# A change to a kernel

A Trainium2 kernel in Tile for eight cores. Each change is traced through the code before it is run; then its result is given, and at the end why.

## The inputs

From the reference program:

~~~python
kernel_name = 'mk_macaron_d1_jaxref_r4_a2a419'
~~~

The reference program's inputs, by name, type and shape, before any split over the cores:

~~~text
L0_attn_x: bfloat16 [4, 2048, 256]
L0_attn_Wq: bfloat16 [256, 256]
L0_attn_bq: bfloat16 [256]
L0_attn_Wk: bfloat16 [256, 256]
L0_attn_bk: bfloat16 [256]
L0_attn_Wv: bfloat16 [256, 256]
L0_attn_bv: bfloat16 [256]
L0_attn_Wo: bfloat16 [256, 256]
L0_attn_bo: bfloat16 [256]
L0_ffn_router_w: bfloat16 [256, 8]
L0_ffn_w1: bfloat16 [256, 1024]
L0_ffn_b1: bfloat16 [1024]
L0_ffn_w2: bfloat16 [1024, 256]
L0_ffn_b2: bfloat16 [256]
~~~

## The kernel

This version passes the check below. Parts that the changes do not touch are left out, as marked.

~~~python
import numpy as np
import ml_dtypes
import concourse.bass as bass
import concourse.tile as tile
from concourse import mybir
from concourse.libnrt import PhysicalAddress, logical_to_physical_core_id
from concourse.kernels.custom_comms.operand import get_peer_info
ACT = mybir.ActivationFunctionType
ALU = mybir.AluOpType
AX = mybir.AxisListType
F32 = mybir.dt.float32
BF = mybir.dt.bfloat16
ET = mybir.EngineType
P = 128
D = 256
NH = 16
NT = 8
CT = 4
CW = CT * P
NF = 8
BLOCKS = ((0, 2), (2, 2), (4, 1), (5, 1), (6, 1), (7, 1))
SCALE = 0.25
EPS = 1e-5
GC0 = 0.7978845608028654
GC1 = 0.044715
HOLD = 1.001
PE_COLS = 1550
ACT_COLS = 400
SHIFT = 20.0
TINY = 1e-36
SUM_MIN = 1e-30
SUM_MAX = 1e33
def input_shard_spec():
    return {"L0_attn_x": (("core_a", "core_b"), "hbm", None)}
def _constants():
    half = 8
    inv = 1.0 / 10000.0 ** (np.arange(half, dtype=np.float32) / half)
    ang = np.outer(np.arange(2048, dtype=np.float32), inv)
    ang = np.concatenate([ang, ang], axis=-1)
    cs = np.concatenate([np.cos(ang), np.sin(ang)], axis=-1).astype(np.float32)
    table = np.zeros((8, 4, 32, 1024), np.float32)
    for r in range(8):
        own = cs[(r % 2) * 1024 : (r % 2 + 1) * 1024]
        own = own.reshape(P, NT, 32).transpose(2, 1, 0).reshape(32, 1024)
        table[r] = own
    ident = np.eye(P, dtype=np.float32).astype(ml_dtypes.bfloat16)
    fold = np.zeros((P, P), np.float32)
    for p in range(P):
        for m in range(P):
            if p // 32 == m // 32 and p % 16 == m % 16:
                fold[p, m] = 1.0
    fold = fold.astype(ml_dtypes.bfloat16)
    sel = np.zeros((P, 68), np.float32)
    for j in range(4):
        for d in range(16):
            sel[32 * j + d, 16 * j + d] = 1.0
        sel[32 * j + 16, 64 + j] = 1.0
    spread = np.zeros((P, 3, P), np.float32)
    for m in range(P):
        spread[32 * (m // 32) + 16, 0, m] = 1.0
        if m % 32 < 16:
            for b in range(2):
                spread[64 * b + 16 * (m // 32) + m % 32, 1 + b, m] = 1.0
    spread = spread.reshape(P, 3 * P).astype(ml_dtypes.bfloat16)
    return table.reshape(1024, 1024), np.concatenate([ident, fold, sel.astype(ml_dtypes.bfloat16)], axis=1), spread
def _route(arm, dst_rank):
    rank = arm.logical % 8
    base = arm.logical - rank
    phys = logical_to_physical_core_id(base + dst_rank, arm.pa.node_id)
    info = get_peer_info(arm.pa, PhysicalAddress.from_phys(phys, node_id=arm.pa.node_id))
    return info.peer_pid, info.peer_routing_id, info.peer_dma_mask
def kernel(tc, ins, outs):
    nc = tc.nc
    table_np, mats_np, spread_np = _constants()
    d_table = nc.inline_tensor(table_np, name="rope_table")
    d_spread = nc.inline_tensor(spread_np, name="spread_bf")
    d_mats = nc.inline_tensor(mats_np, name="mats_bf")
    pid = nc.sync.partition_id()
    x_in = ins["L0_attn_x"][0].rearrange("(p n) d -> p n d", n=NT)
    out_view = outs[0].rearrange("b (h p n) d -> (b h) p n d", h=2, n=NT)
    import contextlib
    with contextlib.ExitStack() as es:
        cp = es.enter_context(tc.sbuf_pool(name="const", bufs=1))
        wp = es.enter_context(tc.sbuf_pool(name="work", bufs=2))
        ptp = es.enter_context(tc.sbuf_pool(name="pt", bufs=4))
        ps_a = es.enter_context(tc.psum_pool(name="ps_a", bufs=1))
        ps_m = es.enter_context(tc.psum_pool(name="ps_m", bufs=1))
        def ctile(shape, dt, name):
            return cp.tile(shape, dt, name=name, tag=name)
        def pmisc(shape, dt, name):
            return ps_m.tile(shape, dt, name=name, tag="misc")
        def pacc(shape, dt, name):
            return ps_a.tile(shape, dt, name=name, tag="acc")
        def pbig(shape, dt, name):
            return ps_s[-1].tile(shape, dt, name=name, tag="s")
        ps_s = []
        xp = [ctile([P, CT, D], BF, f"x{c}") for c in range(2)]
        wraw = {k: ctile([P, 2, D], BF, f"raw{k}") for k in ("Wk", "Wq", "Wv", "Wo")}
        mats = ctile([P, 2 * P + 68], BF, "mats")
        ident, fold, sel = mats[:, 0:P], mats[:, P : 2 * P], mats[:, 2 * P :]
        w1 = ctile([P, 2, 1024], BF, "w1")
        w2 = ctile([P, NF, D], BF, "w2")
        b1r = ctile([NF, P], BF, "b1r")
        blk = ctile([NF, NF, P], BF, "blk")
        rw = ctile([P, 2, 8], BF, "rw")
        rope = ctile([P, 1024], F32, "rope")
        rows = ctile([1, 5, D], BF, "rows")
        def wview(k):
            return ins[k].rearrange("(c p) f -> p c f", p=P)
        nc.sync.dma_start(out=xp[0][:, 0:2, :], in_=x_in[:, 0:2, :])
        nc.scalar.dma_start(out=xp[0][:, 2:4, :], in_=x_in[:, 2:4, :])
        nc.sync.dma_start(out=mats[:], in_=d_mats[:, :])
        nc.scalar.dma_start(out=wraw["Wk"][:], in_=wview("L0_attn_Wk"))
        nc.sync.dma_start(out=wraw["Wq"][:], in_=wview("L0_attn_Wq"))
        nc.scalar.dma_start(out=w1[:], in_=wview("L0_ffn_w1"))
        nc.sync.dma_start(out=b1r[:], in_=ins["L0_ffn_b1"][:].rearrange("(t p) -> t p", p=P))
        nc.sync.dma_start(out=rw[:], in_=wview("L0_ffn_router_w"))
        nc.sync.dma_start(out=wraw["Wv"][:], in_=wview("L0_attn_Wv"))
        nc.sync.dma_start(out=wraw["Wo"][:], in_=wview("L0_attn_Wo"))
        nc.sync.dma_start(out=xp[1][:], in_=x_in[:, CT:, :])
        nc.sync.dma_start(out=w2[:], in_=wview("L0_ffn_w2"))
        nc.sync.dma_start(out=rope[:], in_=d_table[bass.ds(pid * P, P), :])
        spread = ctile([P, 3, P], BF, "spread")
        nc.sync.dma_start(out=spread[:], in_=d_spread[:, :].rearrange("p (k m) -> p k m", k=3))
        for i, k in enumerate(["L0_ffn_b2", "L0_attn_bq", "L0_attn_bk", "L0_attn_bv", "L0_attn_bo"]):
            nc.gpsimd.dma_start(out=rows[0:1, i, :], in_=ins[k][:].unsqueeze(0))
        warm = ctile([P, CW], BF, "warm")
        nc.vector.memset(warm[:], 0.0)
        ones = ctile([1, CW], BF, "ones")
        nc.vector.memset(ones[:], 1.0)
        nhalf = ctile([P, CT], F32, "nhalf")
        nc.gpsimd.memset(nhalf[:], -0.5)
        va = [ctile([P, CT, NH, 32], BF, f"va{c}") for c in range(4)]
        kT = [ctile([P, 4, CW], BF, f"kT{c}") for c in range(4)]
        qT = [ctile([P, 4, CW], BF, f"qT{c}") for c in range(2)]
        b1 = ctile([P, NF], F32, "b1")
        wT = {}
        bqk = {k: ctile([P, 4], F32, f"P{k}") for k in ("bq", "bk")}
        bvb = ctile([P, D], F32, "bvb")
        x1 = [ctile([P, CT, D], F32, f"x1_{c}") for c in range(2)]
        x2 = ctile([P, NT, D], F32, "x2")
        part = [ctile([P, CW], F32, f"part{g}") for g in range(4)]
        early = ctile([P, 16 * (NT - 1) + 3 * P], F32, "early")
        recs = early[:, : 16 * (NT - 1)].rearrange("p (g t j) -> p g t j", g=4, j=4)
        rect = ctile([P, 6], F32, "rect")
        recl = ctile([P, 4], BF, "recl")
        recb = ctile([P, P], F32, "recb")
        tiny = ctile([1, 4], BF, "tiny")
        nc.gpsimd.memset(tiny[:], TINY)
        woP = ctile([P, 4, D], BF, "woP")
        lim = ctile([P, 4], F32, "lim")
        onec = ctile([P, 1], F32, "onec")
        nc.gpsimd.memset(onec[:], 1.0)
        okc = ctile([1, 1], F32, "okc")
        oks = ctile([1, 8, 1], F32, "oks")
        bad = ctile([1, 1], mybir.dt.int32, "bad")
        euler = ctile([P, 1, 8], F32, "euler")
        nc.gpsimd.memset(euler[:], float(np.e))
        def ln_pair_stats(src, a, b, mv, st, tag, stats=True):
            r = wp.tile([P, 2], F32, name=f"rs{tag}{a}", tag="rs", bufs=6)
            for t in range(a, b) if stats else ():
                nc.vector.bn_stats(st[:, t, :], src[:, t, :])
            for t in range(a, b):
                nc.vector.bn_aggr(mv[:, t, :], st[:, t, :])
            (nc.vector if b - a == 1 else nc.gpsimd).tensor_scalar(r[:, : b - a], mv[:, a:b, 1], EPS, None, op0=ALU.add)
            nc.gpsimd.tensor_tensor(r[:, : b - a], r[:, : b - a], nhalf[:, : b - a], op=ALU.pow)
            return r
        def ln_pair_norm(src, dst, a, b, mv, r):
            for t in range(a, b):
                nc.vector.tensor_scalar(dst[:, t, :], src[:, t, :], mv[:, t, 0:1], r[:, t - a : t - a + 1],
                                  op0=ALU.subtract, op1=ALU.mult)
        def early_sums():
            nc.vector.tensor_reduce(rect[:, 4:5], early[:], axis=AX.X, op=ALU.min)
            nc.vector.tensor_reduce(rect[:, 5:6], early[:], axis=AX.X, op=ALU.max)
        def safe_sums():
            nc.vector.tensor_copy(rect[:, 0:4], recl[:])
            nc.vector.tensor_reduce(lim[:, 0:1], rect[:], axis=AX.X, op=ALU.min)
            nc.vector.tensor_reduce(lim[:, 1:2], rect[:], axis=AX.X, op=ALU.max)
            nc.vector.tensor_scalar(lim[:, 2:3], lim[:, 0:1], 1.0 / SUM_MAX, None, op0=ALU.is_ge)
            nc.vector.scalar_tensor_tensor(lim[:, 3:4], lim[:, 1:2], 1.0 / SUM_MIN, lim[:, 2:3],
                                           op0=ALU.is_le, op1=ALU.mult)
        def ln_gen(src, dst, n, tag, before=None, between=None):
            st = wp.tile([P, CT, 6], F32, name=f"st{tag}", tag="st")
            mv = wp.tile([P, CT, 2], F32, name=f"mv{tag}", tag="mv")
# ... lines 185 to 197 left out
        def layernorm(*args, **kw):
            run(ln_gen(*args, **kw))
        work = [0]
        def mm(out, lhsT, rhs, **kw):
            work[0] += rhs.free_size() * rhs.partition_size() // P
            nc.tensor.matmul(out, lhsT=lhsT, rhs=rhs, **kw)
        def tr(out, src, idn):
            work[0] += P
            nc.tensor.transpose(out, src, idn)
        def transpose_gen(src, n, tag, out, pool=None, copy=None):
            w = n * P
            dst = wp.tile([P, 2, w], BF, name=f"tT{tag}", tag=f"tT{n}")
            ps = (pool or pmisc)([P, 2, w], BF, f"tp{tag}")
            for t in range(n):
                if t == 2:
                    yield HOLD
                for c in range(2):
                    tr(ps[:, c, t * P : (t + 1) * P], src[:, t, c * P : (c + 1) * P], ident)
            (copy or nc.vector.tensor_copy)(dst[:], ps[:])
            out.append(dst)
            yield 99
        def transposed(*args, **kw):
            out = []
            run(transpose_gen(*args, out, **kw))
            return out[0]
        def router_mm(xnT, n, tag, lp):
            for t in range(n):
                for c in range(2):
                    mm(lp[:, t, :], lhsT=xnT[:, c, t * P : (t + 1) * P], rhs=rw[:, c, :],
                       start=(c == 0), stop=(c == 1))
            top = wp.tile([P, CT, 8], F32, name=f"rt{tag}", tag="rt")
            d = wp.tile([P, CT, 2], F32, name=f"rd{tag}", tag="rd")
            for t in range(n):
                nc.vector.max(top[:, t, :], lp[:, t, :])
            nc.vector.tensor_tensor(d[:, :n], top[:, :n, 0:2], top[:, :n, 0:1].to_broadcast([P, n, 2]), op=ALU.subtract)
            nc.gpsimd.tensor_tensor(d[:, :n], euler[:, :, 0:2].to_broadcast([P, n, 2]), d[:, :n], op=ALU.pow)
            return d
        def router_w(d, n, tag):
            z = wp.tile([P, CT, 1], F32, name=f"rz{tag}", tag="rz")
            w = wp.tile([P, CT, 1], F32, name=f"rw{tag}", tag="rwt", bufs=4)
            nc.vector.tensor_tensor(z[:, :n], d[:, :n, 0:1], d[:, :n, 1:2], op=ALU.add)
            nc.vector.reciprocal(z[:, :n], z[:, :n])
            nc.vector.scalar_tensor_tensor(d[:, :n], d[:, :n], 0.5, z[:, :n].to_broadcast([P, n, 2]),
                                           op0=ALU.mult, op1=ALU.mult)
            nc.vector.tensor_tensor(w[:, :n], d[:, :n, 0:1], d[:, :n, 1:2], op=ALU.add)
            return w
        def router_last(xnT, lp):
            top = wp.tile([P, 8], F32, name="toplast", tag="toplast", bufs=1)
            d = wp.tile([P, 4], F32, name="dlast", tag="dlast", bufs=1)
            for c in range(2):
                mm(lp[:, 0, :], lhsT=xnT[:, c, :], rhs=rw[:, c, :], start=(c == 0), stop=(c == 1))
            nc.vector.max(top[:], lp[:, 0, :])
            nc.vector.tensor_scalar(d[:, 0:2], top[:, 0:2], top[:, 0:1], None, op0=ALU.subtract)
            nc.gpsimd.tensor_tensor(d[:, 0:2], euler[:, 0, 0:2], d[:, 0:2], op=ALU.pow)
            return d
        def router_last_w(d):
            nc.vector.tensor_scalar(d[:, 2:3], d[:, 0:1], d[:, 1:2], 2.0, op0=ALU.add, op1=ALU.mult)
            nc.vector.reciprocal(d[:, 2:3], d[:, 2:3])
            nc.vector.tensor_scalar(d[:, 3:4], d[:, 1:2], d[:, 2:3], None, op0=ALU.mult)
            w = wp.tile([P, CT, 1], F32, name="wlast", tag="rwt", bufs=4)
            nc.vector.scalar_tensor_tensor(w[:, 0, :], d[:, 0:1], d[:, 2:3], d[:, 3:4], op0=ALU.mult, op1=ALU.add)
            return w
        def ffn2_mm(ps, hT, t):
            mm(ps, lhsT=ones[:, :P], rhs=rows[0:1, 0, :], start=True, stop=False)
            for f in range(NF):
                mm(ps, lhsT=hT[:, f, t * P : (t + 1) * P], rhs=w2[:, f, :], start=False, stop=(f == NF - 1))
                if f % 2 == 1 and f < NF - 1:
                    yield HOLD
        def run(gen):
            for _ in gen:
                pass
        def hidden_direct(xnT, tag, after):
            hT = wp.tile([P, NF, CW], BF, name=f"hT{tag}", tag="hT4", bufs=2)
            for f in range(NF):
                ps = pbig([P, CW], F32, f"hp{tag}{f}")
                for c in range(2):
                    nc.tensor.matmul(ps[:], lhsT=w1[:, c, f * P : (f + 1) * P], rhs=xnT[:, c, :],
                                     start=(c == 0), stop=(c == 1))
                nc.scalar.activation(hT[:, f, :], ps[:], ACT.Gelu_apprx_tanh, bias=b1[:, f : f + 1])
                after(f)
            return hT
        def hidden_last(xnT, tag):
            hT = wp.tile([P, NF, P], BF, name=f"hT{tag}", tag="hT1", bufs=1)
            for a in range(2):
                ps = hidden_bias[a]
                for f in range(4):
                    for c in range(2):
                        mm(ps[:, f, :], lhsT=w1[:, c, (4 * a + f) * P : (4 * a + f + 1) * P], rhs=xnT[:, c, :],
                           start=False, stop=(c == 1 and f == 3))
                nc.scalar.activation(hT[:, 4 * a : 4 * a + 4, :], ps[:], ACT.Gelu_apprx_tanh)
            return hT
# ... lines 289 to 291 left out
        def prep_hidden_bias():
            for a in range(2):
                ps = pbig([P, 4, P], F32, f"hplast{a}")
                mm(ps[:], lhsT=b1r[:], rhs=blk[:, 4 * a : 4 * a + 4, :], start=True, stop=False)
                hidden_bias.append(ps)
        def hidden_tanh(xnT, n, tag, out):
            w = n * P
            hT = wp.tile([P, NF, w], BF, name=f"hT{tag}", tag=f"hT{n}", bufs=2 if n == 4 else 1)
# ... lines 300 to 302 left out
            if npair == 1:
                for f0 in (0, k):
                    ps = pmisc([P, k, w], F32, f"hp{tag}{f0}")
                    for b in range(k):
                        if b == k // 2:
                            yield HOLD
                        for c in range(2):
                            mm(ps[:, b, :], lhsT=w1[:, c, (f0 + b) * P : (f0 + b + 1) * P], rhs=xnT[:, c, :],
                               start=(c == 0), stop=(c == 1))
                    nc.vector.tensor_tensor(hT[:, f0 : f0 + k, :], ps[:],
                                            b1[:, f0 : f0 + k].unsqueeze(2).to_broadcast([P, k, w]), op=ALU.add)
                    if f0 == 0:
                        yield 99
                v = wp.tile([P, s, w], BF, name=f"gv{tag}", tag="gv")
                nc.vector.tensor_tensor(v[:], hT[:], hT[:], op=ALU.mult)
                nc.vector.tensor_scalar(v[:], v[:], GC1, 1.0, op0=ALU.mult, op1=ALU.add)
                nc.vector.tensor_tensor(v[:], v[:], hT[:], op=ALU.mult)
                yield 299
                yield 99
                th = wp.tile([P, s, w], BF, name=f"gt{tag}", tag="gt")
                nc.scalar.activation(th[:], v[:], ACT.Tanh, scale=GC0)
                work[0] -= ACT_COLS
                yield 99
                nc.vector.tensor_scalar(th[:], th[:], 1.0, 0.5, op0=ALU.add, op1=ALU.mult)
                nc.vector.tensor_tensor(hT[:], th[:], hT[:], op=ALU.mult)
                yield 99
                out.append(hT)
                return
            vs, ths = {}, {}
            def span(p):
                return hT[:, p * s : (p + 1) * s, :]
            def square(p, a):
                if a == 0:
                    vs[p] = wp.tile([P, s, w], BF, name=f"gv{tag}{p}", tag="gv")
                h = hT[:, p * s + a * k : p * s + (a + 1) * k, :]
                nc.gpsimd.tensor_tensor(vs[p][:, a * k : (a + 1) * k, :], h, h, op=ALU.mult)
            def cubic(p):
                nc.vector.tensor_scalar(vs[p][:], vs[p][:], GC1, 1.0, op0=ALU.mult, op1=ALU.add)
                nc.vector.tensor_tensor(vs[p][:], vs[p][:], span(p), op=ALU.mult)
            def tanh(p):
                ths[p] = wp.tile([P, s, w], BF, name=f"gt{tag}{p}", tag="gt")
                nc.scalar.activation(ths[p][:], vs[p][:], ACT.Tanh, scale=GC0)
                work[0] -= ACT_COLS
            def finish(p):
                nc.vector.tensor_scalar(ths[p][:], ths[p][:], 1.0, 0.5, op0=ALU.add, op1=ALU.mult)
                nc.vector.tensor_tensor(span(p), ths[p][:], span(p), op=ALU.mult)
            for p in range(npair + 2):
                if p < npair:
                    for a in range(2):
# ... lines 352 to 354 left out
                        for i, (b, c) in enumerate(mms):
                            if i == len(mms) // 2:
                                yield HOLD
                            mm(ps[:, b, :], lhsT=w1[:, c, (f0 + b) * P : (f0 + b + 1) * P], rhs=xnT[:, c, :],
                               start=(c == 0), stop=(c == 1))
                        nc.vector.tensor_tensor(hT[:, f0 : f0 + k, :], ps[:],
# ... lines 361 to 380 left out
        def prep_weight(ps, k):
            for i in range(2):
                for o in range(2):
                    tr(ps[:, i, o * P : (o + 1) * P], wraw[k][:, o, i * P : (i + 1) * P], ident)
        def prep_qk(k):
            ps = pbig([P, 2, D], BF, f"wps{k}")
            prep_weight(ps, k)
            t = ctile([P, 2, NH, 32], BF, f"T{k}")
            v = ps[:].rearrange("p c (h d) -> p c h d", d=16)
            nc.scalar.copy(t[:, :, :, 0:16], v)
            nc.scalar.activation(t[:, :, :, 16:24], v[:, :, :, 8:16], ACT.Copy, scale=-1.0)
            nc.scalar.copy(t[:, :, :, 24:32], v[:, :, :, 0:8])
            wT[k] = t
        def prep_vo():
            ps = pbig([P, 2, 2, D], BF, "wpsvo")
            t = ctile([P, 2, 2, D], BF, "Tvo")
            for i, k in enumerate(("Wv", "Wo")):
                prep_weight(ps[:, i], k)
                wT[k] = t[:, i]
            nc.vector.tensor_copy(t[:], ps[:])
        def prep_bias_rows():
            for i, k in ((1, "bq"), (2, "bk")):
                t = ctile([1, NH, 32], BF, f"T{k}")
                v = rows[0:1, i, :].rearrange("p (h d) -> p h d", d=16)
                nc.gpsimd.tensor_copy(t[:, :, 0:16], v)
                nc.gpsimd.tensor_scalar(t[:, :, 16:24], v[:, :, 8:16], -1.0, None, op0=ALU.mult)
                nc.gpsimd.tensor_copy(t[:, :, 24:32], v[:, :, 0:8])
                wT[k] = t
        def prep_bias():
            ps = pacc([P, 8 + D], F32, "bps")
            for i, k in ((0, "bq"), (1, "bk")):
                for g in range(4):
                    mm(ps[:, 4 * i + g : 4 * i + g + 1], lhsT=wT[k][0:1, 4 * g : 4 * g + 4, :],
                                     rhs=ones[0:1, 0:1], start=True, stop=True)
            mm(ps[:, 8:], lhsT=ones[0:1, :P], rhs=rows[0:1, 3, :], start=True, stop=True)
            def evacuate():
                nc.vector.tensor_copy(bqk["bq"][:], ps[:, 0:4])
                nc.vector.tensor_copy(bqk["bk"][:], ps[:, 4:8])
                nc.vector.tensor_copy(bvb[:], ps[:, 8:])
            return evacuate
        def proj_mm(w, g, xnT, ps):
            for i in range(2):
                mm(ps[:], lhsT=wT[w][:, i, 4 * g : 4 * g + 4, :], rhs=xnT[:, i, :],
                                 start=(i == 0), stop=(i == 1))
                if i == 0:
                    yield HOLD
        def k_group(c, g, xnT, pool):
            ps = pool([P, CW], F32, f"pk{c}{g}")
            yield from proj_mm("Wk", g, xnT, ps)
            nc.vector.scalar_tensor_tensor(kT[c][:, g, :], ps[:], bqk["bk"][:, g : g + 1],
                                           rope[:, c * CW : (c + 1) * CW], op0=ALU.add, op1=ALU.mult)
            yield 199
        def q_group_a(c, g, xnT, pool, out):
            ps = pool([P, CW], F32, f"pq{c}{g}")
            yield from proj_mm("Wq", g, xnT, ps)
            r = wp.tile([P, CW], BF, name=f"rp{c}{g}", tag="rp")
            nc.vector.scalar_tensor_tensor(r[:], ps[:], bqk["bq"][:, g : g + 1],
                                           rope[:, c * CW : (c + 1) * CW], op0=ALU.add, op1=ALU.mult)
            out.append(r)
        def q_group_b(c, g, r, pool, copy):
            ps = pool([P, CW], F32, f"pf{c}{g}")
            mm(ps[:], lhsT=fold, rhs=r[:], start=True, stop=True)
            copy(qT[c][:, g, :], ps[:])
        def q_group(c, g, xnT, pool):
            out = []
            yield from q_group_a(c, g, xnT, pool, out)
            yield 199
            q_group_b(c, g, out[0], pool, nc.vector.tensor_copy)
            yield 199
        def v_proj(c, xnT, pools):
            for t0, pool in ((0, pools[0]), (2, pools[1])):
                ps = pool([P, 2, D], F32, f"pv{c}{t0}")
                for b in range(2):
# ... lines 454 to 456 left out
                    for i in range(2):
                        mm(ps[:, b, :], lhsT=xnT[:, i, t * P : (t + 1) * P], rhs=wT["Wv"][:, i, :],
                                         start=(i == 0), stop=(i == 1))
                for b in range(2):
# ... lines 461 to 463 left out
        def exchange(c):
            with tc.collective(replica_groups=[list(range(8))], shared_outs=[kT[2 + c][:], va[2 + c][:]], sems=1,
                               alternate_barrier_sems=True) as cc:
                (recv,) = cc.sems
                for arm in tc.SwitchCoreId([ET.Pool], n=128):
                    peer_pid, rid, mask = _route(arm, (arm.logical % 8) ^ 1)
                    cc.remote_dma(kT[2 + c][:], kT[c][:], remote_sem=recv, pid=peer_pid, routing_id=rid, dma_engine_mask=mask)
                    cc.remote_dma(va[2 + c][:], va[c][:], remote_sem=recv, pid=peer_pid, routing_id=rid, dma_engine_mask=mask)
                    n = 2 * bin(mask).count("1")
                    cc.wait_inc(recv, n, acquire=[kT[2 + c][:], va[2 + c][:]])
        def share_flag():
            with tc.collective(replica_groups=[list(range(8))], shared_outs=[oks[:]], sems=1) as cc:
                (recv,) = cc.sems
                cc.remote_dma_broadcast_einops(oks[:], okc[:], remote_sem=recv, repeat="R p f -> S p R f")
                cc.wait_inc(recv, 16, acquire=[oks[:]])
        def gather(y, rbuf, t0, n, last=False, redo=False):
            q = nc.gpsimd if redo else nc.sync
            (nc.scalar if last else q).dma_start(out=out_view[0][:, t0 : t0 + n, :], in_=y[:])
            with tc.collective(replica_groups=[list(range(8))], shared_outs=[rbuf[:]], sems=1,
                               alternate_barrier_sems=True) as cc:
                (recv,) = cc.sems
                for arm in tc.SwitchCoreId([ET.Pool, ET.SP], n=128):
# ... lines 486 to 501 left out
            def seg(name, q0, n, kts, partial):
                m = 512 // n
                for g in range(4):
                    for i in range(0, len(kts), m):
                        for j in range(4):
                            units.append(dict(seg=name, q0=q0, n=n, g=g, j=j, kts=kts[i : i + m], first=i == 0,
                                              last=i + m >= len(kts), partial=partial, id=len(units)))
# ... lines 509 to 514 left out
        tiles = mk_tiles()
        acc_now = [None]
        def emit_qk(b, extra=0):
            s = pbig([P, 3, CW], F32, f"s{b['id']}")
            for x in range(extra):
                nc.tensor.matmul(s[:, x % 3, :], lhsT=warm[:, :P], rhs=warm[:], start=True, stop=True)
            for m in range(4):
                for x, u in enumerate(b["units"]):
# ... lines 523 to 526 left out
                    nc.tensor.matmul(s[:, x, m * n : (m + 1) * n],
                                     lhsT=kT[kc][32 * j : 32 * j + 32, g, kk * P : (kk + 1) * P],
                                     rhs=qT[u["q0"] // CW][32 * j : 32 * j + 32, g, u["q0"] % CW : u["q0"] % CW + n],
                                     start=True, stop=True, tile_position=(32 * j, 0))
            b["s"] = s
        def emit_exp(b):
            k = len(b["units"])
            pt = ptp.tile([P, 3, CW], BF, name=f"p{b['id']}", tag="pt")
            nc.scalar.activation(pt[:, :k, :], b["s"][:, :k, :], ACT.Exp, scale=SCALE, bias=-SHIFT)
            for x, u in enumerate(b["units"]):
                u["p"] = pt[:, x, :]
        def emit_pv(units):
            if units[0]["first"] and units[0]["j"] == 0:
                acc_now[0] = ps_a.tile([P, CW], F32, name=f"acc{units[0]['id']}", tag="acc")
            acc = acc_now[0]
            for m in range(4):
                for u in units:
# ... lines 544 to 547 left out
                    nc.tensor.matmul(acc[32 * j : 32 * j + 32, :n], lhsT=va[kc][:, kk, 4 * g + j, :],
                                     rhs=u["p"][:, m * n : (m + 1) * n],
                                     start=(u["first"] and m == 0), stop=(u["last"] and m == len(u["kts"]) - 1),
                                     tile_position=(0, 32 * j))
            u = units[-1]
            if not (u["last"] and u["j"] == 3):
                return None
            n, g = u["n"], u["g"]
            if u["seg"] == NT + 1 and g == 3:
                return acc
            with tc.high_priority():
# ... lines 559 to 564 left out
                fin = wp.tile([P, 2 * P], BF, name=f"fin{u['id']}", tag="fin", bufs=4)
                if u["partial"] == 2:
                    nc.vector.scalar_tensor_tensor(fin[:, :n], acc[:, :n], TINY, part[g][:, u["q0"] : u["q0"] + n],
                                                   op0=ALU.add, op1=ALU.add)
                else:
                    nc.vector.tensor_scalar(fin[:, :n], acc[:, :n], TINY, None, op0=ALU.add)
                return fin
        ctx_of = {}
        done_g = {}
        def norm_gen(fin, t0, n, g, name):
            if g == 0:
                ctx_of[t0] = wp.tile([P, n, D], BF, name=f"ctx{name}", tag=f"ctxq{t0}", bufs=1)
            ctx = ctx_of[t0]
            yield 99
            ps = pmisc([P, n, 68], F32, f"nz{name}{g}")
            for t in range(n):
                mm(ps[:, t, :], lhsT=fin[:, t * P : (t + 1) * P], rhs=sel, start=True, stop=True)
            rec = recs[:, g, t0 : t0 + n, :]
            nc.vector.reciprocal(rec, ps[:, :, 64:68])
            nc.vector.tensor_tensor(
                ctx[:, :, g * 64 : (g + 1) * 64].rearrange("p t (j d) -> p t j d", d=16),
                ps[:, :, 0:64].rearrange("p t (j d) -> p t j d", d=16),
                rec.unsqueeze(3).to_broadcast([P, n, 4, 16]), op=ALU.mult)
            done_g[t0] = done_g.get(t0, 0) + 1
        def norm_last(fin, g):
            yield 99
            ps = pmisc([P, P], F32, f"nzl{g}")
            mm(ps[:], lhsT=spread[:, 0, :], rhs=fin[:, :P], start=True, stop=True)
            at = 16 * (NT - 1) + g * P
            if g == 0:
                ctx_of["T"] = wp.tile([P, 4, P], BF, name="ctxT", tag="anT", bufs=1)
            ctxT = ctx_of["T"]
            rec = early[:, at : at + P]
            nc.vector.reciprocal(rec, ps[:])
            nc.vector.tensor_tensor(ctxT[:, g, :], fin[:, :P], rec, op=ALU.mult)
            done_g[NT - 1] = g + 1
        last_sums = []
        pending = []
        def sum_last(units):
            pending.extend(units)
            if done_g.get(NT - 1, 0) < 3:
                return
            if not last_sums:
                last_sums.append(pmisc([P, 4], F32, "sums"))
                mm(last_sums[0][:], lhsT=ones[:, :P], rhs=tiny[:], start=True, stop=False)
            while pending:
                u = pending.pop(0)
                for m in range(4):
                    end = u["last"] and u["j"] == 3 and m == 3
                    mm(last_sums[0][:, u["j"] : u["j"] + 1], lhsT=u["p"][:, m * P : (m + 1) * P],
                       rhs=va[0][:, 0, 0, 16:17], start=False, stop=end)
            if end:
                with nc.allow_low_precision(reason="operand of a bf16 matmul"):
                    nc.vector.reciprocal(recl[:], last_sums[0][:])
        def normalize_last(acc, ps, dps):
            for j in range(4):
                mm(ps[32 * j : 32 * j + 32, :], lhsT=recl[:, j : j + 1].to_broadcast([P, 32]), rhs=ident,
                   start=True, stop=True, tile_position=(0, 32 * j))
            nc.vector.tensor_copy(recb[:], ps)
            nc.vector.tensor_tensor(ctx_of["T"][:, 3, :], acc[:, :P], recb[:], op=ALU.mult)
            warm_up(dps, 1)
            done_g[NT - 1] = 4
        def project_last(ps):
            ctxT = ctx_of["T"]
            mm(ps, lhsT=ones[:, :P], rhs=rows[0:1, 4, :], start=True, stop=False)
            for g in range(3):
                mm(ps, lhsT=ctxT[:, g, :], rhs=woP[:, g, :], start=False, stop=False)
        def spread_wo():
            for i in range(2):
                ps = pmisc([P, 2, D], F32, f"wop{i}")
                for b in range(2):
                    mm(ps[:, b, :], lhsT=spread[:, 1 + b, :], rhs=wT["Wo"][:, i, :], start=True, stop=True)
                    if b == 0:
                        yield HOLD
                nc.vector.tensor_copy(woP[:, 2 * i : 2 * i + 2, :], ps[:])
                yield 99
        def warm_up(ps, n):
            for i in range(n):
                mm(ps[:], lhsT=warm[:, :P], rhs=warm[:], start=True, stop=True)
        def exact_head(t, g, j, dst):
            rows_j = slice(32 * j, 32 * j + 32)
            tag = f"e{t}{g}{j}"
            mx = wp.tile([P, 4], F32, name=f"mx{tag}", tag="mx")
            ss = []
            for x in range(2):
                s = pbig([P, 2, CW], F32, f"s{tag}{x}")
                for y in range(2):
                    mm(s[:, y, :], lhsT=qT[t // CT][rows_j, g, (t % CT) * P : (t % CT + 1) * P],
                                     rhs=kT[2 * x + y][rows_j, g, :], start=True, stop=True, tile_position=(32 * j, 0))
                nc.vector.tensor_reduce(mx[:, x : x + 1], s[:].rearrange("p a w -> p (a w)"), axis=AX.X, op=ALU.max)
                ss.append(s)
            nc.vector.tensor_tensor(mx[:, 2:3], mx[:, 0:1], mx[:, 1:2], op=ALU.max)
            nc.vector.tensor_scalar(mx[:, 3:4], mx[:, 2:3], -SCALE, None, op0=ALU.mult)
            acc = pacc([P, 32], F32, f"acc{tag}")
            for x in range(2):
                pt = ptp.tile([P, 2, CW], BF, name=f"p{tag}{x}", tag="pt")
                nc.scalar.activation(pt[:], ss[x][:], ACT.Exp, scale=SCALE, bias=mx[:, 3:4])
                tp = pmisc([P, 2, CW], BF, f"tp{tag}{x}")
                for kt in range(8):
                    c, kk = divmod(kt, CT)
                    tr(tp[:, c, kk * P : (kk + 1) * P], pt[:, c, kk * P : (kk + 1) * P], ident)
                pT = ptp.tile([P, 2, CW], BF, name=f"pT{tag}{x}", tag="pt")
                nc.vector.tensor_copy(pT[:], tp[:])
                for kt in range(8):
                    c, kk = divmod(kt, CT)
                    mm(acc[:], lhsT=pT[:, c, kk * P : (kk + 1) * P], rhs=va[2 * x + c][:, kk, 4 * g + j, :],
                                     start=(x == 0 and kt == 0), stop=(x == 1 and kt == 7))
            nc.vector.reciprocal(mx[:, 0:1], acc[:, 16:17])
            nc.vector.tensor_scalar(dst, acc[:, 0:16], mx[:, 0:1], None, op0=ALU.mult)
        def finish_gen(t0, n, last, rbuf, mark=""):
            tag = f"q{t0}{mark}"
            if last:
                ps = tail_po[0]
                mm(ps, lhsT=ctx_of["T"][:, 3, :], rhs=woP[:, 3, :], start=False, stop=True)
                nc.vector.tensor_tensor(x2[:, t0, :], ps, x1[t0 // CT][:, t0 % CT, :], op=ALU.add)
                yield 99
            else:
                out = []
                yield from transpose_gen(ctx_of[t0], n, f"c{tag}", out)
                cT = out[0]
            for a in range(0, n, 2) if not last else ():
                k = min(2, n - a)
                ps = pmisc([P, k, D], F32, f"po{tag}{a}")
                for b in range(k):
                    t = a + b
                    mm(ps[:, b, :], lhsT=ones[:, :P], rhs=rows[0:1, 4, :], start=True, stop=False)
                    for i in range(2):
                        mm(ps[:, b, :], lhsT=cT[:, i, t * P : (t + 1) * P], rhs=wT["Wo"][:, i, :],
                                         start=False, stop=(i == 1))
                    if b < k - 1:
                        yield HOLD
                T = t0 + a
                nc.vector.tensor_tensor(x2[:, T : T + k, :], ps[:], x1[T // CT][:, T % CT : T % CT + k, :], op=ALU.add)
                yield 199 if a + 2 < n else 99
            if last:
# ... lines 700 to 702 left out
            xn = wp.tile([P, n, D], BF, name=f"xn{tag}", tag=f"xn{n}", bufs=2 if n == 4 else 1)
            yield from ln_gen(src, xn, n, tag, between=safe_sums if last else None)
            if last:
# ... lines 706 to 710 left out
                cnt = pacc([1, 1], F32, "cnt")
                mm(cnt[:], lhsT=lim[:, 3:4], rhs=onec[:], start=True, stop=True)
                nc.scalar.copy(okc[:], cnt[:])
                share_flag()
# ... lines 715 to 725 left out
            y = wp.tile([P, n, D], BF, name=f"y{tag}", tag=f"yq{t0}", bufs=1)
            for t in range(n):
                ps = pmisc([P, D], F32, f"fp{tag}{t}")
                yield from ffn2_mm(ps[:], hT, t)
                nc.vector.scalar_tensor_tensor(y[:, t, :], ps[:], w[:, t, :], x2[:, t0 + t, :],
                                               op0=ALU.mult, op1=ALU.add)
                yield 99
            gather(y, rbuf, t0, n, last, bool(mark))
        def chunk1_gen(hT, wl):
            w = wl[0]
            pss = {}
            for t0 in range(0, CT, 2):
# ... lines 738 to 742 left out
                for b in range(2):
                    nc.vector.scalar_tensor_tensor(x1[1][:, t0 + b, :], ps[:, b, :], w[:, t0 + b, :], xp[1][:, t0 + b, :],
                                                   op0=ALU.mult, op1=ALU.add)
                yield 199 if t0 == 0 else 99
            xn = wp.tile([P, CT, D], BF, name="anB", tag="xn4", bufs=2)
# ... lines 748 to 759 left out
        with tc.manual_schedule(engines={ET.PE, ET.Activation, ET.DVE, ET.Pool}):
            start_pool = contextlib.ExitStack()
            ps_f = start_pool.enter_context(tc.psum_pool(name="ps_f", bufs=1))
            ps_s.append(start_pool.enter_context(tc.psum_pool(name="ps_start", bufs=3)))
            ffn_ps = [ps_f.tile([P, k, D], F32, name=f"ff{i}", tag=f"ff{i}") for i, k in enumerate((2, 1, 1))]
            wps = pacc([P, CW], F32, "warmps")
            dummy = wp.tile([P, 1], F32, name="dummy", tag="dummy", bufs=1)
            nc.scalar.activation(dummy[:], warm[:, 0:1], ACT.Gelu_apprx_tanh)
            warm_up(wps, 8)
            def bias2(i):
                k = 2 if i == 0 else 1
                nc.tensor.matmul(ffn_ps[i][:], lhsT=ones[:, :P], rhs=rows[0:1, 0:1, :].to_broadcast([1, k, D]),
                                 start=True, stop=False)
            pss = [ffn_ps[max(t - 1, 0)][:, t % 2 if t < 2 else 0, :] for t in range(CT)]
            def half_transpose(src, dst, ps, h, copy):
                for t in range(2 * h, 2 * h + 2):
                    for c in range(2):
                        nc.tensor.transpose(ps[:, c, (t % 2) * P : (t % 2 + 1) * P], src[:, t, c * P : (c + 1) * P], ident)
                copy(dst[:, :, h * 2 * P : (h + 1) * 2 * P], ps[:])
            xn = wp.tile([P, CT, D], BF, name="xnA", tag="xn4", bufs=2)
            st = wp.tile([P, CT, 6], F32, name="stA", tag="st")
            mv = wp.tile([P, CT, 2], F32, name="mvA", tag="mv")
            xnT = wp.tile([P, 2, CW], BF, name="tTA", tag="tT4")
# ... lines 783 to 791 left out
            b1ps = pmisc([P, NF], BF, "b1ps")
            nc.tensor.transpose(b1ps[:], b1r[:], ident[:NF, :NF])
            nc.scalar.copy(b1[:], b1ps[:])
            prep_bias_rows()
# ... lines 796 to 798 left out
            def ffn2_f(hT, f, t):
                nc.tensor.matmul(pss[t], lhsT=hT[:, f, t * P : (t + 1) * P], rhs=w2[:, f, :],
                                 start=False, stop=(f == NF - 1 and t > 0))
            keep = {}
            xnB = wp.tile([P, CT, D], BF, name="xnB", tag="xn4", bufs=2)
            def after(f):
                if f == 0:
                    lp = pmisc([P, CT, 8], F32, "lpA")
                    keep["d"] = router_mm(xnT, CT, "A", lp)
                    nc.gpsimd.tensor_copy(blk[:], ident[0:NF, 0:NF].unsqueeze(2).to_broadcast([NF, NF, P]))
                if f == 1:
                    keep["evac"] = prep_bias()
                if f == 3:
                    keep["evac"]()
                    stB = wp.tile([P, CT, 6], F32, name="stB", tag="st")
                    mvB = wp.tile([P, CT, 2], F32, name="mvB", tag="mv")
# ... lines 815 to 829 left out
            def residual(t):
                nc.vector.scalar_tensor_tensor(x1[0][:, t, :], pss[t], w[:, t, :], xp[0][:, t, :],
                                               op0=ALU.mult, op1=ALU.add)
            xn = wp.tile([P, CT, D], BF, name="anA", tag="anA", bufs=1)
            an = wp.tile([P, 2, CW], BF, name="anT", tag="anT", bufs=1)
            sta = wp.tile([P, CT, 6], F32, name="sta", tag="st")
            mva = wp.tile([P, CT, 2], F32, name="mva", tag="mv")
# ... lines 837 to 840 left out
            rl = {t: wp.tile([P, 2], F32, name=f"rsa{t}", tag="rs", bufs=6) for t in (2, 3)}
            def last_aggr(t):
                nc.vector.bn_aggr(mva[:, t, :], sta[:, t, :])
            def last_rstd(t):
                nc.vector.tensor_scalar(rl[t][:, 0:1], mva[:, t, 1:2], EPS, None, op0=ALU.add)
                nc.gpsimd.tensor_tensor(rl[t][:, 0:1], rl[t][:, 0:1], nhalf[:, 0:1], op=ALU.pow)
# ... lines 847 to 859 left out
            def after_b(f):
                if f == 3:
                    half_transpose(xn, an, pmisc([P, 2, 2 * P], BF, "tpa0"), 0, nc.vector.tensor_copy)
                if f == 4:
                    half_transpose(xn, an, pacc([P, 2, 2 * P], BF, "tpa1"), 1, nc.vector.tensor_copy)
                if f == 6:
                    run(q_group_a(0, 0, an, pmisc, rq))
                if f == 7:
                    run(k_group(0, 0, an, pacc))
                    q_group_b(0, 0, rq[0], pmisc, nc.vector.tensor_copy)
            hB = hidden_direct(xnTB, "B", after_b)
            nc.scalar.activation(dummy[:], nhalf[:, 0:1], ACT.Exp)
            start_pool.close()
            ps_s.append(es.enter_context(tc.psum_pool(name="ps_s", bufs=2, reuse_waits="tile")))
            emit_qk(tiles[0])
            emit_exp(tiles[0])
            run(v_proj(0, an, (pmisc, pacc)))
            def router_b_gen():
                lp = pmisc([P, CT, 8], F32, "lpB")
                d = router_mm(xnTB, CT, "B", lp)
                yield 99
                yield 99
                yield 99
                wB.append(router_w(d, CT, "B"))
                yield 99
            wB = []
            def start_gen():
                yield from k_group(0, 1, an, pmisc)
                yield from q_group(0, 1, an, pmisc)
                yield from k_group(0, 2, an, pmisc)
                yield from q_group(0, 2, an, pmisc)
                yield from k_group(0, 3, an, pmisc)
                exchange(0)
                yield from q_group(0, 3, an, pmisc)
# ... lines 894 to 896 left out
            def dummies():
                debt[0] = max(debt[0] + PE_COLS - 3 * CW // 2 - work[0], -CW // 2)
                work[0] = 0
                extra = min(max(round(debt[0] / CW), 0), 3)
                debt[0] -= extra * CW
                return extra
# ... lines 903 to 919 left out
            def pump_norm():
                if norms and safe[0]:
                    started[0] = next(norms[0], None) is not None
                    if not started[0]:
                        norms.pop(0)
                        skip[0] = 0
                        return True
                return False
# ... lines 928 to 947 left out
                        def late(t0=t0, n=n, direct=(t0 == 7)):
                            while done_g.get(t0, 0) < 4:
                                yield 99
                            yield from finish_gen(t0, n, direct, rbufs[t0])
# ... lines 952 to 982 left out
        with tc.If(unsafe != 0, preferred_fallthrough_block=False):
            for t in range(NT):
                t0, n = next((a, b) for a, b in BLOCKS if a <= t < a + b)
                if t == t0:
                    ctx_of[t0] = wp.tile([P, n, D], BF, name=f"ctxr{t0}", tag=f"ctxq{t0}", bufs=1)
# ... lines 988 to 993 left out
~~~

## The check

Each version is built for the chip and then run in the instruction-level simulator with its race detector on. The run must end, and the outputs must be finite and agree with the reference within bounds. A version can fail by a data race, a semaphore race, a deadlock, NaN or inf, wrong values, a read of memory that it has not written, or a refusal by the build. The simulator fills memory that was never written with NaN and refuses most reads of bytes that still belong to an earlier tile. Tile gives a tile its slot at its first write; tiles of one tag take their slots in the order in which the code first writes them, while other ready work may be reordered; a deadlock over slots is found when the kernel is built. The race detector takes semaphore waits and drains, with what follows from them, as order. Queue order serves between TensorE's matmuls and transposes, except in the row-tile case below; on another engine it does not order a compute instruction's write after an earlier compute instruction's read, whatever the distance. It also counts as data races, when nothing orders them, two engines on one PSUM bank and 32-partition quadrant, reads included; two matmuls from different row tiles of one tiling mode into one bank and quadrant; and two Pool instructions in which different Q7 cores both read or both write the same 16 partitions, the cores being counted from each operand's start partition. A wait on an engine's compute instruction covers its earlier compute instructions. Most reads of SBUF or PSUM bytes last written under another tensor's name are refused, padding included.

## Change 1, to the kernel above

~~~diff
--- before.py
+++ after.py
@@ -55,13 +55,12 @@
         for d in range(16):
             sel[32 * j + d, 16 * j + d] = 1.0
         sel[32 * j + 16, 64 + j] = 1.0
-    spread = np.zeros((P, 3, P), np.float32)
+    spread = np.zeros((P, 2, P), np.float32)
     for m in range(P):
-        spread[32 * (m // 32) + 16, 0, m] = 1.0
         if m % 32 < 16:
             for b in range(2):
-                spread[64 * b + 16 * (m // 32) + m % 32, 1 + b, m] = 1.0
-    spread = spread.reshape(P, 3 * P).astype(ml_dtypes.bfloat16)
+                spread[64 * b + 16 * (m // 32) + m % 32, b, m] = 1.0
+    spread = spread.reshape(P, 2 * P).astype(ml_dtypes.bfloat16)
     return table.reshape(1024, 1024), np.concatenate([ident, fold, sel.astype(ml_dtypes.bfloat16)], axis=1), spread
 def _route(arm, dst_rank):
     rank = arm.logical % 8
@@ -82,7 +81,7 @@
     with contextlib.ExitStack() as es:
         cp = es.enter_context(tc.sbuf_pool(name="const", bufs=1))
         wp = es.enter_context(tc.sbuf_pool(name="work", bufs=2))
-        ptp = es.enter_context(tc.sbuf_pool(name="pt", bufs=4))
+        ptp = es.enter_context(tc.sbuf_pool(name="pt", bufs=5))
         ps_a = es.enter_context(tc.psum_pool(name="ps_a", bufs=1))
         ps_m = es.enter_context(tc.psum_pool(name="ps_m", bufs=1))
         def ctile(shape, dt, name):
@@ -120,8 +119,8 @@
         nc.sync.dma_start(out=xp[1][:], in_=x_in[:, CT:, :])
         nc.sync.dma_start(out=w2[:], in_=wview("L0_ffn_w2"))
         nc.sync.dma_start(out=rope[:], in_=d_table[bass.ds(pid * P, P), :])
-        spread = ctile([P, 3, P], BF, "spread")
-        nc.sync.dma_start(out=spread[:], in_=d_spread[:, :].rearrange("p (k m) -> p k m", k=3))
+        spread = ctile([P, 2, P], BF, "spread")
+        nc.sync.dma_start(out=spread[:], in_=d_spread[:, :].rearrange("p (k m) -> p k m", k=2))
         for i, k in enumerate(["L0_ffn_b2", "L0_attn_bq", "L0_attn_bk", "L0_attn_bv", "L0_attn_bo"]):
             nc.gpsimd.dma_start(out=rows[0:1, i, :], in_=ins[k][:].unsqueeze(0))
         warm = ctile([P, CW], BF, "warm")
@@ -140,14 +139,13 @@
         x1 = [ctile([P, CT, D], F32, f"x1_{c}") for c in range(2)]
         x2 = ctile([P, NT, D], F32, "x2")
         part = [ctile([P, CW], F32, f"part{g}") for g in range(4)]
-        early = ctile([P, 16 * (NT - 1) + 3 * P], F32, "early")
+        early = ctile([P, 16 * (NT - 1) + 12], F32, "early")
         recs = early[:, : 16 * (NT - 1)].rearrange("p (g t j) -> p g t j", g=4, j=4)
         rect = ctile([P, 6], F32, "rect")
         recl = ctile([P, 4], BF, "recl")
         recb = ctile([P, P], F32, "recb")
         tiny = ctile([1, 4], BF, "tiny")
         nc.gpsimd.memset(tiny[:], TINY)
-        woP = ctile([P, 4, D], BF, "woP")
         lim = ctile([P, 4], F32, "lim")
         onec = ctile([P, 1], F32, "onec")
         nc.gpsimd.memset(onec[:], 1.0)
@@ -586,17 +584,25 @@
                 ps[:, :, 0:64].rearrange("p t (j d) -> p t j d", d=16),
                 rec.unsqueeze(3).to_broadcast([P, n, 4, 16]), op=ALU.mult)
             done_g[t0] = done_g.get(t0, 0) + 1
+        def spread_heads(ps, rec):
+            for j in range(4):
+                mm(ps[32 * j : 32 * j + 32, :], lhsT=rec[:, j : j + 1].to_broadcast([P, 32]), rhs=ident,
+                   start=True, stop=True, tile_position=(0, 32 * j))
         def norm_last(fin, g):
             yield 99
-            ps = pmisc([P, P], F32, f"nzl{g}")
-            mm(ps[:], lhsT=spread[:, 0, :], rhs=fin[:, :P], start=True, stop=True)
-            at = 16 * (NT - 1) + g * P
+            ps = pmisc([P, P + 4], F32, f"nzl{g}")
+            mm(ps[:, P:], lhsT=fin[:, :P], rhs=sel[:, 64:68], start=True, stop=True)
             if g == 0:
                 ctx_of["T"] = wp.tile([P, 4, P], BF, name="ctxT", tag="anT", bufs=1)
             ctxT = ctx_of["T"]
-            rec = early[:, at : at + P]
-            nc.vector.reciprocal(rec, ps[:])
-            nc.vector.tensor_tensor(ctxT[:, g, :], fin[:, :P], rec, op=ALU.mult)
+            rec = early[:, 16 * (NT - 1) + 4 * g : 16 * (NT - 1) + 4 * g + 4]
+            nc.vector.reciprocal(rec, ps[:, P:])
+            low = wp.tile([P, 4], BF, name=f"low{g}", tag="low")
+            nc.vector.tensor_copy(low[:], rec)
+            if g < 2:
+                yield 99
+            spread_heads(ps[:, :P], low)
+            nc.vector.tensor_tensor(ctxT[:, g, :], fin[:, :P], ps[:, :P], op=ALU.mult)
             done_g[NT - 1] = g + 1
         last_sums = []
         pending = []
@@ -617,23 +623,23 @@
                 with nc.allow_low_precision(reason="operand of a bf16 matmul"):
                     nc.vector.reciprocal(recl[:], last_sums[0][:])
         def normalize_last(acc, ps, dps):
-            for j in range(4):
-                mm(ps[32 * j : 32 * j + 32, :], lhsT=recl[:, j : j + 1].to_broadcast([P, 32]), rhs=ident,
-                   start=True, stop=True, tile_position=(0, 32 * j))
+            spread_heads(ps, recl)
             nc.vector.tensor_copy(recb[:], ps)
             nc.vector.tensor_tensor(ctx_of["T"][:, 3, :], acc[:, :P], recb[:], op=ALU.mult)
             warm_up(dps, 1)
             done_g[NT - 1] = 4
         def project_last(ps):
-            ctxT = ctx_of["T"]
+            ctxT, woP = ctx_of["T"], ctx_of["wo"]
             mm(ps, lhsT=ones[:, :P], rhs=rows[0:1, 4, :], start=True, stop=False)
             for g in range(3):
                 mm(ps, lhsT=ctxT[:, g, :], rhs=woP[:, g, :], start=False, stop=False)
         def spread_wo():
+            woP = wp.tile([P, 4, D], BF, name="woP", tag="anA", bufs=1)
+            ctx_of["wo"] = woP
             for i in range(2):
                 ps = pmisc([P, 2, D], F32, f"wop{i}")
                 for b in range(2):
-                    mm(ps[:, b, :], lhsT=spread[:, 1 + b, :], rhs=wT["Wo"][:, i, :], start=True, stop=True)
+                    mm(ps[:, b, :], lhsT=spread[:, b, :], rhs=wT["Wo"][:, i, :], start=True, stop=True)
                     if b == 0:
                         yield HOLD
                 nc.vector.tensor_copy(woP[:, 2 * i : 2 * i + 2, :], ps[:])
@@ -675,7 +681,7 @@
             tag = f"q{t0}{mark}"
             if last:
                 ps = tail_po[0]
-                mm(ps, lhsT=ctx_of["T"][:, 3, :], rhs=woP[:, 3, :], start=False, stop=True)
+                mm(ps, lhsT=ctx_of["T"][:, 3, :], rhs=ctx_of["wo"][:, 3, :], start=False, stop=True)
                 nc.vector.tensor_tensor(x2[:, t0, :], ps, x1[t0 // CT][:, t0 % CT, :], op=ALU.add)
                 yield 99
             else:
~~~

### Trace

1. The hunks, in order.
 - `spread` goes from `[P, 3, P]` to `[P, 2, P]`, and its plane 0 is dropped.
 - Pool `pt` goes from 4 to 5 slots.
 - The `spread` tile and its DMA follow the new shape.
 - `early` shrinks from 112 + 384 to 112 + 12 columns. Constant `woP` is removed.
 - `spread_heads` is new. `norm_last` now makes a `[P, P + 4]` tile of tag `misc`, adds tile `low` (tag `low`), and adds a second `yield 99` for g < 2.
 - `normalize_last` calls `spread_heads`.
 - `project_last` and `finish_gen` read `ctx_of["wo"]`. `spread_wo` allocates `woP` from `wp`, tag `anA`, and indexes `spread[:, b, :]`.

2. Does the constant still match its reader? For m = 37 and b = 1 the host writes row 64 + 16 + 5 = 85 of plane 1. The matmul uses `lhsT=spread[:, b, :]`, so output row 37 takes row 85 of `wT["Wo"]`, head 1 of the second half, d = 5. The inline array is 128 by 256, and the DMA splits it with k=2 into 2 × 128. Rows with m % 32 ≥ 16 stay zero in both planes. Nobody printed reads an index 2. The renumbering is consistent.

3. Is there space for a fifth `pt` slot? One slot is 3 × 512 × 2 = 3072 bytes per partition. Freed: `early` 372 × 4 = 1488, `woP` 4 × 256 × 2 = 2048, `spread` 128 × 2 = 256, together 3792. Two `low` slots of 8 bytes, padded to 32, cost 64. The net is 656 bytes less than before, so no overflow arises.

4. Are the arithmetic and layout of `norm_last` right? `mm(ps[:, P:], lhsT=fin[:, :P], rhs=sel[:, 64:68])` gives, for query q and head j, fin[32j + 16, q], because `sel[32 * j + 16, 64 + j] = 1.0`. That row is the head's sum. The reciprocal lands in `rec`. `spread_heads` then computes, on output rows 32j to 32j+31, sum over k of low[k, j] · ident[k, q] = low[q, j]. The product with `fin[:, :P]` is therefore the normalized transposed context. The bf16 rounding of the reciprocal is a relative error under half a percent, the form that `recl` already has for g = 3. Pad rows meet zero rows of `woP`.

5. Are the operands legal? The tile is 132 fp32 = 528 bytes, within one 2 KiB bank. The final product has one PSUM input and one SBUF input. The Trainium skill's PSUM page says that a start matmul clears written-bits and not data over the bank and quadrant. Each matmul here is start and stop by itself, so nothing accumulates across that clear. The four matmuls are column tiles (0, 32j), all in one row tile, with K = 128. They target different quadrants, so the two-row-tile conflict does not arise.

6. Does a PE write meet a DVE read in that bank? The reciprocal reads `ps[:, P:]`, `low` is copied from `rec`, and the matmuls read `low`. That data chain orders the PE writes after the DVE read.

7. Are all 12 new `early` columns written? Slices are 112–115, 116–119 and 120–123 for g = 0, 1, 2, each on 128 partitions. This covers the whole 124-column tile together with `recs`. `early_sums` has its caller in lines left out. Its place relative to g = 2 cannot be fixed here, and the longer path for g = 0 and 1 could move g = 2 later.

8. Does the `anA` slot belong to someone when `woP` is first written? Its printed earlier tile is `xn` named "anA", `[P, CT, D]` bf16, 2048 bytes, the same size. Its readers are the two `half_transpose` calls in `after_b`, f = 3 and f = 4, traced before `start_pool.close()`. `spread_wo` needs `wT["Wo"]`, and its call lies in a part left out. No later tile of tag `anA` is printed. All four planes are written, two per trip. The slot handover closes on those reads.

9. Does the second `yield 99` leave anything open? Before it, `ps` has been allocated and written by the first matmul. After it, `spread_heads(ps[:, :P], low)` writes `ps` again and the product reads it. Tag `misc` lives in `ps_m` with `bufs=1`. If another generator writes a `misc` tile during that yield, its PE write needs the slot released. The release needs the four later matmuls. PE is under `tc.manual_schedule(engines={ET.PE, ...})`, so those sit behind the waiting write. That would be a cycle found at build.

10. What does the existing code do at its yields? `transpose_gen`, `proj_mm`, `spread_wo` and `ffn2_mm` yield HOLD while their PSUM tile is open, and yield 99 or 199 after the evacuation. The old `norm_last` and `norm_gen` yielded only before calling `pmisc`. The new yield is the first printed 99 with an open `misc` tile.

11. Can a filler run there? `pump_norm` advances with `if norms and safe[0]`, sets `started[0]` and returns True only when the generator ends. On the mid-tile yield it sets `started[0]` True and returns False, just as on the initial yield, and does not look at the yielded value. Thus `safe` protects a filler's open tile from the norm. The reverse protection would have to lie in lines left out.

12. Is filler work live then? Block (6, 1) has its `late` generator waiting for `done_g` of 4, reached about when the units of block 7 begin. It then needs a transpose, projection, layer norm, hidden layer and ffn2, many `misc` tiles and yields. Units for one g of a single-tile block are 16, in tiles of three, so g = 0 of block 7 finishes after about six tiles. An overlap with g = 0 or g = 1 is likely. For g = 2 the yield is skipped, so that trip is atomic.

13. Do the other additions need waits of their own? `low` has two slots. Its use at g = 2 comes after the matmuls of g = 0 in code order through the same generator list. `sum_last` opens its long-lived `misc` tile only after `done_g` is 3, past all three norms. Neither adds another cycle.

14. Weighing: values, space, legality and the `anA` handover close. The one serious place is the `yield 99` inside a live single-slot `misc` tile. The printed part of `pump_norm` reports "not finished" exactly as for the harmless first yield, and fillers with `misc` tiles should be in flight. If a filler steps there, the build finds a slot deadlock before anything runs. A gate in lines left out could prevent it. The forecast leans narrowly to a deadlock, with a pass the close alternative.

Verdict before the run: it deadlocks (chance of passing: 47 in 100).

### Result

The version deadlocked.

~~~text
concourse.bass_interp.DeadlockException: Deadlock detected!
Tile tpq6_5851 (needed by I-5852, InstMatmult from kernel.py::204) is waiting for a slot of tag 'misc' of pool 'ps_m' (bufs=1); all of that tag's slots are held by nzl0_5844.
If the tiles on a line above must be live at the same time, raise bufs= for their tag or give some of them another tag.
Core 0, ins I-5853, InstMatmult from kernel.py::204 deadlocked waiting for instruction I-5852, InstMatmult from kernel.py::204 to start in instruction I-5853
Core 0, ins I-5854, InstTensorCopy from kernel.py::214 deadlocked waiting for instruction I-5853, InstMatmult from kernel.py::204 to complete in instruction I-5854
Core 0, ins I-5854, InstTensorCopy from kernel.py::214 deadlocked waiting for instruction I-5852, InstMatmult from kernel.py::204 to complete in instruction I-5854
Core 0, ins I-5858, InstMatmult from kernel.py::518 deadlocked waiting for instruction I-5853, InstMatmult from kernel.py::204 to start in instruction I-5858
Core 0, ins I-5859, InstMatmult from kernel.py::525 deadlocked waiting for instruction I-5858, InstMatmult from kernel.py::518 to start in instruction I-5859
Core 0, ins I-5860, InstMatmult from kernel.py::525 deadlocked waiting for instruction I-5859, InstMatmult from kernel.py::525 to start in instruction I-5860
Core 0, ins I-5860, InstMatmult from kernel.py::525 deadlocked waiting for instruction I-5858, InstMatmult from kernel.py::518 to start in instruction I-5860
Core 0, ins I-5861, InstMatmult from kernel.py::525 deadlocked waiting for instruction I-5860, InstMatmult from kernel.py::525 to start in instruction I-5861
Core 0, ins I-5861, InstMatmult from kernel.py::525 deadlocked waiting for instruction I-5859, InstMatmult from /opt
~~~

## Trying a fix

Step 9 found this fault: `nzl0_5844` holds the only `misc` slot across the new `yield 99`, and I-5852, writing `tpq6_5851`, waits ahead of its `spread_heads` matmuls. A repair must release the tile before yielding; a second tile afterwards keeps the yield.

~~~diff
--- before.py
+++ after.py
@@ -591,17 +591,18 @@
         def norm_last(fin, g):
             yield 99
-            ps = pmisc([P, P + 4], F32, f"nzl{g}")
-            mm(ps[:, P:], lhsT=fin[:, :P], rhs=sel[:, 64:68], start=True, stop=True)
+            sums = pmisc([P, 4], F32, f"nzs{g}")
+            mm(sums[:], lhsT=fin[:, :P], rhs=sel[:, 64:68], start=True, stop=True)
             if g == 0:
                 ctx_of["T"] = wp.tile([P, 4, P], BF, name="ctxT", tag="anT", bufs=1)
             ctxT = ctx_of["T"]
             rec = early[:, 16 * (NT - 1) + 4 * g : 16 * (NT - 1) + 4 * g + 4]
-            nc.vector.reciprocal(rec, ps[:, P:])
+            nc.vector.reciprocal(rec, sums[:])
             low = wp.tile([P, 4], BF, name=f"low{g}", tag="low")
             nc.vector.tensor_copy(low[:], rec)
             if g < 2:
                 yield 99
-            spread_heads(ps[:, :P], low)
-            nc.vector.tensor_tensor(ctxT[:, g, :], fin[:, :P], ps[:, :P], op=ALU.mult)
+            ps = pmisc([P, P], F32, f"nzl{g}")
+            spread_heads(ps[:], low)
+            nc.vector.tensor_tensor(ctxT[:, g, :], fin[:, :P], ps[:], op=ALU.mult)
             done_g[NT - 1] = g + 1
         last_sums = []
~~~

The reciprocal is the last use of `nzs{g}` and comes before the yield, so a filler may take `misc` there. `nzl{g}` is written and read with no yield between, in four column tiles that cover all its rows. No slot or SBUF byte is added. What remains is timing: the yield for g = 0 and 1 could delay g = 2 past `early_sums`, whose call is left out. A pass is the likely outcome. Chance of passing: 85 in 100.

The patched version passed the check.

The pass confirms that the patch cures the fault for the check: `nzs{g}` has its last reader before the yield, and `nzl{g}` opens and closes after it. The patched version was not run on a chip. The forecast rested on left-out lines for `early_sums`; the pass shows no failure there. The patch keeps the extra yield, and gives up only the shared `[P, P + 4]` tile. The try's sentence that a repair must release the tile before yielding is too strict: a gate that keeps other users of `misc` out at that yield would break the wait as well.

## Why change 1 failed

The deciding rule comes from the code and the message: with one slot in a tag and a fixed PE order, a tile that still awaits PE work must not be held across a yield that lets another user of the tag in.

Before the change `norm_last` yielded only before `pmisc`; matmul, reciprocal and product then followed without a break.

On a chip. The build stops while the instructions are being ordered, so no program exists and nothing reaches a chip.

The trace in hindsight. The forecast was right, and by the right cause. Step 9 decided it; steps 10 and 11 supported it with the yield convention and with `pump_norm` returning False in mid-tile.

Step 3 is false: "The net is 656 bytes less". It padded `low` to 32 bytes but not `early`, whose 496 bytes pad to 512. That frees 1472, so 3776 − 3136 = 640; the conclusion stands. Step 10 is also wrong in a detail: `proj_mm` and `ffn2_mm` themselves yield only HOLD, and the 99 or 199 after the evacuation comes from their callers; the convention is as it says.

Steps 11 and 12 rested on left-out lines for such a gate and for the overlap. The result settles both: block 6's transpose came in at g = 0. The caller of `early_sums` in step 7 and the `spread_wo` call in step 8 were left out too; the patched version passes with both unchanged.

To carry over. When a change adds a yield inside a generator that shares a single-slot PSUM tag with other generators under a manual PE schedule, check that every tile of that tag has had its last use traced before the yield, that its remaining uses cannot queue behind work that waits for the slot, or that the caller admits no other user of the tag there.
